# A change to a kernel

A Trainium2 kernel in raw Bass. Each change is traced through the code before it is run; then its result is given, and at the end why.

## The inputs

From the reference program:

~~~python
kernel_name = 'mk_decoder_postln_d1_seqx_r2_0a5fe8'
~~~

The reference program's inputs, by name, type and shape:

~~~text
x: float32 [16, 256, 512]
ctx_1024: float32 [16, 256, 512]
L0_attn_norm_w: float32 [512]
L0_attn_in_proj_w: float32 [2320, 512]
L0_attn_conv_w: float32 [1280, 4]
L0_attn_conv_b: float32 [1280]
L0_attn_dt_bias: float32 [16]
L0_attn_A_log: float32 [16]
L0_attn_D: float32 [16]
L0_attn_ssm_norm_w: float32 [1024]
L0_attn_out_proj_w: float32 [512, 1024]
L0_attn_post_norm_w: float32 [512]
L0_attn_gate_w: float32 [1376, 512]
L0_attn_up_w: float32 [1376, 512]
L0_attn_down_w: float32 [512, 1376]
L0_xattn_Wq: float32 [512, 512]
L0_xattn_bq: float32 [512]
L0_xattn_Wk: float32 [512, 512]
L0_xattn_bk: float32 [512]
L0_xattn_Wv: float32 [512, 512]
L0_xattn_bv: float32 [512]
L0_xattn_Wo: float32 [512, 512]
L0_xattn_bo: float32 [512]
L0_ffn_w1: float32 [2048, 512]
L0_ffn_b1: float32 [2048]
L0_ffn_w2: float32 [512, 2048]
L0_ffn_b2: float32 [512]
~~~

## The kernel

This version passes the check below. Parts that the changes do not touch are left out, as marked.

~~~python
import concourse.bass as bass
from concourse import mybir
from contextlib import ExitStack
F32 = mybir.dt.float32
F32R = mybir.dt.float32r
F16 = mybir.dt.float16
F8 = mybir.dt.float8e4
ALU = mybir.AluOpType
ACT = mybir.ActivationFunctionType
AX = mybir.AxisListType
P = 128
BATCH, SEQ, DM = 16, 256, 512
TOK = BATCH * SEQ
NT = 512
NP = TOK // NT
TT = NT // P
KD = DM // P
# ... lines 18 to 23 left out
RMS_EPS, LN_EPS = 1e-6, 1e-5
# ... lines 25 to 28 left out
HG = DM // P
HF = 4 * DM
KF = HF // P
# ... lines 32 to 41 left out
def step_0(i):
    return isinstance(i, int) and i == 0
def final(i):
    return isinstance(i, int) and i == NP - 1
def steps(eng, main):
    main(0)
    with eng.Fori(1, NP - 1) as i:
        main(i)
    main(NP - 1)
# ... lines 51 to 85 left out
class Shared:
    def __init__(self, nc, sem):
        sb = Place(nc, "sh")
        sb.start(ROOM)
        self.xf = sb("xf", [P, TT, DM])
# ... lines 91 to 96 left out
        self.junk = sb("junk", [P, DM], mybir.dt.bfloat16)
# ... lines 98 to 103 left out
class Weights:
# ... lines 105 to 108 left out
        last = {}
# ... lines 110 to 163 left out
    def by_pool(self, pool, upto):
        G = self.nc.gpsimd
        for p in self.pieces[self.pool_next:upto]:
            pool.wait_ge(*p["hi_at"])
            G.tensor_tensor(p["lo"], p["staged"], p["hi"].bitcast(F32), ALU.subtract).then_inc(self.su.pool_lo, 1)
# ... lines 169 to 172 left out
AT_COLS = (("bq", HG), ("bk", HG), ("bv", DM), ("bo", DM), ("qscale", 1))
QM_COLS = (("b1", KF), ("b2", DM))
# ... lines 175 to 184 left out
def stage_mixer(nc, sem, su, sh, ps, x, h1, inp):
# ... lines 186 to 188 left out
    sb = Place(nc, "mx")
# ... lines 190 to 194 left out
    wout_hi, wout_lo = sb("wout_hi", [P, KI, DM], F32R), sb("wout_lo", [P, KI, DM], F32R)
# ... lines 196 to 206 left out
    xr = sb("xr", [P, TT, DM])
# ... lines 208 to 223 left out
    stats, mv = sb("stats", [P, 2, 6]), sb("mv", [P, 2, 2])
# ... lines 225 to 230 left out
    xf, u_hi, u_lo, ident, eps, mhalf, junk, ms, rs0, rs = (
        sh.xf, sh.u_hi, sh.u_lo, sh.ident, sh.rms_eps, sh.mhalf, sh.junk, sh.ms, sh.rs0, sh.rs)
    Y, BC, MISC = ps[4], ps[5:7], ps[7]
    CB = [ps[5], ps[6]] + [ps[n % 4] for n in range(2, NCONV)]
    def win(o, e):
        if o < DI:
            return wz_hi, wz_lo, slice(o, e)
        return wx_hi, wx_lo, slice(o - DI, e - DI)
# ... lines 239 to 253 left out
    names = ("bn x0 xr st dtp dtc dtt in G dat bc zp xt y out ss a nab ee u ln c rec c2 sp dt dta da dah dal "
# ... lines 255 to 258 left out
    def ahead(i):
        return isinstance(i, int) and i == NP - 1
# ... lines 261 to 264 left out
    def x_bank(c):
        return ps[2 + c] if c < 2 else MISC
    def sync(sp):
        xs, hs = tokens(x), tokens(h1)
        def main(i):
# ... lines 270 to 275 left out
            if final(i):
                sp.wait_ge(s["sl"], NCONV * NP)
                sp.wait_ge(s["G"], NP)
# ... lines 279 to 291 left out
    def scalar(act):
        A = nc.scalar.activation
        d = {k: v[:, :, :] for k, v in dts.items()}
        def square(i, t):
# ... lines 296 to 298 left out
            A(junk[:, :], xf[:, t, :], ACT.Square, scale=DM ** -0.5, accum_out=ms[:, t:t + 1]).then_inc(s["sq"], 1)
        def norm(i, t):
            act.wait_ge(s["r"], i + 1)
            A(xf[:, t, :], xf[:, t, :], ACT.Copy, scale=rs[:, t:t + 1]).then_inc(s["un"], 1)
# ... lines 303 to 308 left out
        def first(i):
            for t, waste in ((1, junk[:, :]), (2, zs[0][:, :])):
                act.wait_ge(*((s["x0"], 16) if t == 1 else (s["xf"], 16)))
                A(waste, xf[:, t, :], ACT.Square, scale=DM ** -0.5, accum_out=ms[:, t:t + 1]).then_inc(s["sq"], 1)
            norm(i, 0)
# ... lines 314 to 326 left out
        def silu(i, n):
            c = CH[n]
            act.wait_ge(s["cv"], 3 * NCONV * i + 3 * (n + 1))
            if n == 0:
                at(act, s["G"], i)
# ... lines 332 to 337 left out
        def zsilu(i, c):
# ... lines 339 to 341 left out
            A(zs[c % 2][:, :], MISC[:, :], ACT.Silu).then_inc(s["z"], 1)
        def take_dt(i):
            act.wait_ge(s["dtp"], i + 1)
            A(cT[:, :], MISC[:, :], ACT.Copy).then_inc(s["dtc"], 1)
# ... lines 346 to 356 left out
        def main(i):
# ... lines 358 to 372 left out
            for n in range(2, NCONV - 1):
                if n == NCONV - 4:
                    act.wait_ge(s["G"], i + 1)
                    at(act, s["M"], 2 * NH * i)
                    A(g0[:, :], MISC[:, :], ACT.Copy).then_inc(s["Ge"], 1)
# ... lines 378 to 387 left out
            for j in range(KI):
# ... lines 389 to 395 left out
                if j in (5, 6):
                    norm(i + 1, 2 * j - 10)
                    norm(i + 1, 2 * j - 9)
# ... lines 399 to 422 left out
    def gpsimd(pool):
        G = nc.gpsimd.tensor_tensor
        def first(i):
            at(pool, s["un"], TT * i)
            pool.wait_ge(s["sq"], TT * i + TT - 2)
            G(rs0[:, :], ms[:, :], eps[:, :], ALU.add).then_inc(s["r0"], 1)
            pool.wait_ge(s["r0"], i + 1)
            G(rs[:, :], rs0[:, :], mhalf[:, :], ALU.pow).then_inc(s["r"], 1)
        def add_squares(i, j):
            pool.wait_ge(s["gs"], 2 * KI * i + 2 * j + 2)
            at(pool, s["acc"], 7 * i + j - 1)
            G(acc[:, :], acc[:, :], sq[:, :], ALU.add).then_inc(s["acc"], 1)
        def main(i):
# ... lines 436 to 439 left out
            for h in range(NH):
                pool.wait_ge(s["sc"], NH * i + h + 1)
                G(m0[h % 4][:, :], m0[h % 4][:, :], g0[:, :], ALU.mult).then_inc(s["M"], 1)
                G(m1[h % 4][:, :], m1[h % 4][:, :], g1[:, :], ALU.mult).then_inc(s["M"], 1)
# ... lines 444 to 452 left out
            G(rg[:, :], v0[:, :], mhalf[:, :], ALU.pow).then_inc(s["rg"], 1)
            if not final(i):
                pool.wait_ge(s["xr"], 16 * i + 16)
            for n, t in () if final(i) else enumerate(OUT):
                pool.wait_ge(s["ho"], TT * i + n + 1)
                G(xr[:, t, :], xr[:, t, :], m0[t][:, :], ALU.add).then_inc(s["h1"], 1)
        pool.wait_ge(su.dve, dve_0 + 4)
        pool.wait_ge(s["r0"], 1)
        G(rs[:, :], rs0[:, :], mhalf[:, :], ALU.pow).then_inc(s["r"], 1)
        steps(pool, main)
    def vector(dve):
        V = nc.vector
# ... lines 465 to 471 left out
        def first(i):
            V.memset(eps[:, :], RMS_EPS).then_inc(su.dve, 1)
            V.memset(mhalf[:, :], -0.5).then_inc(su.dve, 1)
            V.memset(sh.ln_eps[:, :], LN_EPS).then_inc(su.dve, 1)
# ... lines 476 to 478 left out
            for n, t in enumerate((0, TT - 1)):
                dve.wait_ge(*((s["x0"], 16) if t == 0 else (s["xf"], 16)))
                V.bn_stats(stats[:, n, :], xf[:, t, :]).then_inc(s["bn"], 1)
                dve.wait_ge(s["bn"], 3 * n + 1)
                V.bn_aggr(mv[:, n, :], stats[:, n, :]).then_inc(s["bn"], 1)
                dve.wait_ge(s["bn"], 3 * n + 2)
                V.scalar_tensor_tensor(ms[:, t:t + 1], mv[:, n, 0:1], mv[:, n, 0:1], mv[:, n, 1:2], ALU.mult,
                                       ALU.add).then_inc(s["bn"], 1)
            dve.wait_ge(s["sq"], 2)
            dve.wait_ge(s["bn"], 6)
            V.tensor_scalar(rs0[:, :], ms[:, :], RMS_EPS, None, ALU.add).then_inc(s["r0"], 1)
# ... lines 490 to 499 left out
            V.tensor_tensor(w_dt[:, :, :], w_hi[:, :, cut].bitcast(F32), w_lo[:, :, cut].bitcast(F32), ALU.add).then_inc(su.dve, 1)
# ... lines 501 to 506 left out
        def conv(i, n):
# ... lines 508 to 511 left out
            for back in range(1, DCONV):
                if back > 1:
                    dve.wait_ge(s["cv"], 3 * NCONV * i + 3 * n + back - 1)
                V.scalar_tensor_tensor(dst[:, :, back:SEQ], src[:, :, 0:SEQ - back], conv_w[:, c, 3 - back:4 - back],
                                       dst[:, :, back:SEQ], ALU.mult, ALU.add).then_inc(s["cv"], 1)
        def scan(i, h):
# ... lines 518 to 522 left out
            V.tensor_tensor_scan(m0[h % 4][:, :], bank[:, :], eye0[:, :], 0.0, ALU.mult, ALU.add)
            V.tensor_tensor_scan(m1[h % 4][:, 0:P], bank[:, P:SEQ], ident[:, :], 0.0, ALU.mult, ALU.add)
            V.tensor_tensor_scan(m1[h % 4][:, P:2 * P], bank[:, SEQ + P:2 * SEQ], ident[:, :], 0.0, ALU.mult,
                                 ALU.add).then_inc(s["sc"], 1)
# ... lines 527 to 538 left out
        def dt_first(i):
            dve.wait_ge(s["dtt"], i + 1)
            V.tensor_tensor(d["a"], MISC[:, 0:TT * NH].rearrange("p (t h) -> p t h", h=NH), dt_bias[:, :, :],
                            ALU.add).then_inc(s["a"], 1)
            dve.wait_ge(s["a"], i + 1)
            V.scalar_tensor_tensor(d["nab"], d["a"], -1.0, d["a"], ALU.mult, ALU.min).then_inc(s["nab"], 1)
        def dt_second(i):
            dve.wait_ge(s["ee"], i + 1)
            V.tensor_scalar(d["u"], d["ee"], 1.0, None, ALU.add).then_inc(s["u"], 1)
            dve.wait_ge(s["u"], i + 1)
            V.scalar_tensor_tensor(d["c"], d["u"], -1.0, d["ee"], ALU.add, ALU.subtract).then_inc(s["c"], 1)
            V.reciprocal(d["rec"], d["u"]).then_inc(s["rec"], 1)
        def dt_third(i):
# ... lines 552 to 558 left out
            V.scalar_tensor_tensor(d["dt"], d["a"], 0.0, d["sp"], ALU.max, ALU.add).then_inc(s["dt"], 1)
# ... lines 560 to 563 left out
        def main(i):
# ... lines 565 to 599 left out
            for j in range(KI):
# ... lines 601 to 610 left out
                V.scalar_tensor_tensor(xc[:, j, :], xc[:, j, :], d_col[:, j:j + 1], Y[:, :], ALU.mult,
                                       ALU.add).then_inc(s["t"], 1)
# ... lines 613 to 630 left out
            V.tensor_scalar(v0[:, :], Y[:, 0:TT], 1.0 / DI, RMS_EPS, ALU.mult, ALU.add).then_inc(s["sse"], 1)
# ... lines 632 to 637 left out
            for t in range(TT) if final(i) else ():
                V.scalar_tensor_tensor(xr[:, t, :], ps[t][:, :], rg[:, t:t + 1], xr[:, t, :], ALU.mult,
                                       ALU.add).then_inc(s["h1"], 1)
        first(0)
        steps(dve, main)
    def tensor(pe):
        T = nc.tensor
# ... lines 645 to 655 left out
        def first(i):
            pe.wait_ge(su.dve, dve_0 + 6)
            for n in range(IDLE):
                T.matmul(MISC[:, :], daT[:, 0:P], daT[:, :], start=True, stop=True)
            for k in range(KD):
                turn(i, k)
        def project(bank, e, also=None):
# ... lines 663 to 677 left out
        def z_in(i, c):
# ... lines 679 to 686 left out
            project(MISC, E_Z + P * c).then_inc(s["zp"], 1)
# ... lines 688 to 731 left out
        def dt_in(i):
# ... lines 733 to 738 left out
            for u in (u_hi, u_lo):
                for k in range(KD):
                    last = T.matmul(MISC[CW * k:CW * (k + 1), :], w_dt[:, k, :], u[:, k, :].bitcast(F32), start=u is u_hi,
                                    stop=u is u_lo)
            last.then_inc(s["dtp"], 1)
        def turn_dt(i):
            for t in range(TT):
                last = T.matmul(MISC[:, NH * t:NH * t + NH], cT[:, P * t:P * t + P], sel_dt, start=True, stop=True)
            last.then_inc(s["dtt"], 1)
        def main(i):
# ... lines 749 to 766 left out
            for b in range(2):
                o = SEQ * b
                T.matmul(MISC[:, o:o + SEQ], bT[:, o:o + P], cT[:, o:o + SEQ], start=True, stop=True)
                last = T.matmul(BC[1][:, P * b:P * b + P], bT[:, o + P:o + SEQ], cT[:, o + P:o + SEQ], start=True, stop=True)
            last.then_inc(s["G"], 1)
# ... lines 772 to 815 left out
def residual_statistics(nc, dve, s, i, r, stats, mv):
    for t in range(TT):
        dve.wait_ge(s["res"], TT * i + t + 1)
        nc.vector.bn_stats(stats[:, t, :], r[:, t, :]).then_inc(s["bn"], 1)
    for t in range(TT):
        dve.wait_ge(s["res"], TT)
        dve.wait_ge(s["bn"], TT * i + TT)
        nc.vector.bn_aggr(mv[:, t, :], stats[:, t, :]).then_inc(s["mv"], 1)
def residual_norm(nc, dve, s, i, r, stats, mv, rstd, out):
    residual_statistics(nc, dve, s, i, r, stats, mv)
    dve.wait_ge(s["rstd"], i + 1)
    for t in range(TT):
        nc.vector.tensor_scalar(out[:, t, :], r[:, t, :], mv[:, t, 0:1], rstd[:, t:t + 1], ALU.subtract,
                                ALU.mult).then_inc(s["ln"], 1)
def residual_rstd(nc, pool, s, i, mv, var, rstd, eps, mhalf):
    at(pool, s["ln"], TT * i)
    pool.wait_ge(s["mv"], TT * i + TT)
    nc.gpsimd.tensor_tensor(var[:, :], mv[:, :, 1], eps[:, :], ALU.add).then_inc(s["var"], 1)
    pool.wait_ge(s["var"], i + 1)
    nc.gpsimd.tensor_tensor(rstd[:, :], var[:, :], mhalf[:, :], ALU.pow).then_inc(s["rstd"], 1)
def stage_gated_mlp(nc, sem, su, sh, ps, prev, x, h1, x1, inp):
    me = Stage()
    smalls, dve_0 = su.stage(smalls=0, dves=0)
    sb = Place(nc, "gm")
# ... lines 840 to 848 left out
    def down_of(c):
        dn_hi[c], dn_lo[c] = sb(f"dn_hi{c}", [P, DM], F32R), sb(f"dn_lo{c}", [P, DM], F32R)
# ... lines 851 to 860 left out
    r = sb("r", [P, TT, DM])
    sb.start(SEG[5])
    xr = sb("xr", [P, TT, DM])
# ... lines 864 to 870 left out
    stats, mv = sb("stats", [P, TT, 6]), sb("mv", [P, TT, 2])
    var, rstd = sb("var", [P, TT]), sb("rstd", [P, TT])
# ... lines 873 to 893 left out
    B = NP
    names = "hr xr st gt up dn sg m mh ml hx res bn mv var rstd ln".split()
# ... lines 896 to 902 left out
    def norm(dve, i, t):
        dve.wait_ge(s["rstd"], i + 1)
        nc.vector.tensor_scalar(r[:, t, :], r[:, t, :], mv[:, t, 0:1], rstd[:, t:t + 1], ALU.subtract,
                                ALU.mult).then_inc(s["ln"], 1)
    me.store, me.norm = store, norm
    def sync(sp):
        xs, hs, os = tokens(x), tokens(h1), tokens(x1)
        def main(i):
# ... lines 911 to 916 left out
            if final(i):
                me.nxt.load_small(sp)
                sp.wait_ge(s["hx"], TT * NP)
# ... lines 920 to 924 left out
                sp.wait_ge(s["ml"], KM * NP)
# ... lines 926 to 929 left out
        sp.wait_ge(prev.s["st"], 16 * NP)
        sp.wait_ge(*wt.lows())
        steps(sp, main)
    def scalar(act):
        A = nc.scalar.activation
        def stats_norm(i):
            act.wait_ge(s["xf"], 16 * (i + B) + 16)
            for t in range(TT):
                act.wait_ge(s["sq"], TT * (i + B) + t - 2)
                A(junk[:, :], hf[:, t, :], ACT.Square, scale=DM ** -0.5, accum_out=ms[:, t:t + 1]).then_inc(s["sq"], 1)
# ... lines 940 to 957 left out
        def main(i):
# ... lines 959 to 961 left out
            for j in range(KM):
                if step_0(i):
                    if j == 0:
                        act.wait_ge(prev.s["out"], KI * NP)
                    elif j == 2:
                        act.wait_ge(prev.s["st"], 16 * NP)
# ... lines 968 to 991 left out
    def gpsimd(pool):
        G = nc.gpsimd.tensor_tensor
        def first(i):
            pool.wait_ge(s["un"], TT * (i + B))
            pool.wait_ge(s["sq"], TT * (i + B) + TT - 2)
            G(rs0[:, :], ms[:, :], rms_eps[:, :], ALU.add).then_inc(s["r0"], 1)
            pool.wait_ge(s["r0"], i + B + 1)
            G(rs[:, :], rs0[:, :], mhalf[:, :], ALU.pow).then_inc(s["r"], 1)
        def main(i):
            pool.wait_ge(s["xr"], 16 * i + 16)
            pool.wait_ge(s["hr"], 16 * i + 16)
            for t in range(TT):
                G(r[:, t, :], r[:, t, :], xr[:, t, :], ALU.add).then_inc(s["hx"], 1)
# ... lines 1005 to 1009 left out
            residual_rstd(nc, pool, s, i, mv, var, rstd, ln_eps, mhalf)
        steps(pool, main)
    def vector(dve):
        V = nc.vector
# ... lines 1014 to 1028 left out
        def main(i):
            if step_0(i):
                wt.low(dve, split_by(0))
            for j in range(KM):
                product(i, j)
                if j == 0 and not step_0(i):
                    for t in range(TT):
                        me.norm(dve, i - 1, t)
                if step_0(i):
                    if j == 2:
                        dve.wait_ge(prev.s["st"], 16 * NP)
# ... lines 1040 to 1055 left out
            for t in range(TT):
                V.tensor_tensor(r[:, t, :], ps[t][:, :], r[:, t, :], ALU.add).then_inc(s["res"], 1)
            residual_statistics(nc, dve, s, i, r, stats, mv)
        steps(dve, main)
    def tensor(pe):
        T = nc.tensor
        def turn(i, k):
            if k == 0:
                if isinstance(i, int) and i == NP:
# ... lines 1065 to 1074 left out
        def project(bank, way, j, n):
            hi, lo, cut = gu_hi[j // 4], gu_lo[j // 4], slice(P * (j % 4), P * (j % 4) + n)
# ... lines 1077 to 1080 left out
        def gate_up(i, j):
# ... lines 1082 to 1084 left out
            if step_0(i) and j == 1:
                pe.wait_ge(prev.s["sse"], NP)
# ... lines 1087 to 1090 left out
        def down(i, j):
            n = rows(j)
            if j == 0 and step_0(i):
                pe.wait_ge(prev.s["h1"], TT * NP)
            elif j == 0:
                pe.wait_ge(s["res"], TT * i)
# ... lines 1097 to 1118 left out
def stage_attention(nc, sem, su, sh, ps, prev, x1, x2, inp):
# ... lines 1120 to 1123 left out
    sb = Place(nc, "at")
    w = {}
    def weight_of(n):
        w[n] = (sb(f"{n}_hi", [P, KD, DM], F32R), sb(f"{n}_lo", [P, KD, DM], F32R))
# ... lines 1128 to 1148 left out
    v = sb("v", [P, TT, DM])
# ... lines 1150 to 1153 left out
    r = sb("r", [P, TT, DM])
# ... lines 1155 to 1159 left out
    stats, mv = sb("stats", [P, TT, 6]), sb("mv", [P, TT, 2])
    var, rstd = sb("var", [P, TT]), sb("rstd", [P, TT])
    part = columns(cols, AT_COLS)
    bq, bk, bv, bo, qscale = (part[n] for n in ("bq", "bk", "bv", "bo", "qscale"))
    xf, u_hi, u_lo, ident, eps, mhalf = sh.xf, sh.u_hi, sh.u_lo, sh.ident, sh.ln_eps, sh.mhalf
    SC, PT, O, AB = ps[0:4], ps[4], ps[5], ps[6:8]
    B = 2 * NP
    pieces = []
    def weight(n, g):
        if n in ("wq", "wk"):
            e = slice(P * g, P * g + P)
# ... lines 1171 to 1179 left out
    names = ("cf xr st chi clo proj phi pout S nm e pt pte pv ou rinv rhi rlo rt rte rb on "
             "ohi olo hx res bn mv var rstd ln").split()
# ... lines 1182 to 1220 left out
    def before(i, slot, more=True):
# ... lines 1222 to 1258 left out
        V = nc.vector
# ... lines 1260 to 1264 left out
    me.projected = before(NP - 1, AHEAD) + TT
    me.load_small, me.load_context, me.constants = load_small, load_context, constants
    me.context_high, me.context_low = context_high, context_low
    def sync(sp):
# ... lines 1269 to 1272 left out
        def main(i):
            sp.wait_ge(prev.s["st"], 16 * NP - 16 if step_0(i) else 16 * NP)
# ... lines 1275 to 1279 left out
            if final(i):
                sp.wait_ge(s["clo"], KD * NP)
# ... lines 1282 to 1284 left out
            if step_0(i):
                prev.store(sp, NP - 1)
# ... lines 1287 to 1293 left out
        sp.wait_ge(s["st"], 16 * (NP - 1))
# ... lines 1295 to 1297 left out
        store(NP - 1)
    def scalar(act):
# ... lines 1300 to 1329 left out
        def round_out(i, g):
            act.wait_ge(s["on"], HG * i + g + 1)
            at(act, s["proj"], 0 if step_0(i) else before(i, 8) + 1)
            if step_0(i) and g == 0:
                act.wait_ge(prev.s["st"], 16 * NP)
# ... lines 1335 to 1340 left out
                    take_rT(*turn_in(i, n))
                exp(i, n, 1)
                if n in TURN:
                    split_u(i + 1, TURN[n][0])
                if has(i, 2 * n, more):
                    round_qk(i, 2 * n)
                elif ahead(i, 2 * n) is not None:
                    me.nxt.relu(act, 0, ahead(i, 2 * n), bank(i, 2 * n))
                exp(i, n, 2)
                if n == 0 and not step_0(i):
                    heads_out(i - 1, HG - 1)
                elif n % 2 == 0 and n > 0:
                    heads_out(i, n // 2 - 1)
                if more and n in CTX:
                    context_high(act, i + 1, CTX[n][0])
                if not more and n == 3:
                    act.wait_ge(s["proj"], before(i, 4) + 1)
                    act.wait_ge(su.small, me.nxt.smalls)
                    me.nxt.wt.high(act, 1)
                exp(i, n, 3)
                if step_0(i):
                    wt.high(act, 13 + n)
                if n in TURN:
                    split_u(i + 1, TURN[n][1])
                if more and n in CTX:
                    context_high(act, i + 1, CTX[n][1])
                if out_in(i, n):
                    round_out(*out_in(i, n))
                if has(i, 2 * n + 1, more):
                    round_qk(i, 2 * n + 1)
                elif ahead(i, 2 * n + 1) is not None:
                    me.nxt.relu(act, 0, ahead(i, 2 * n + 1), bank(i, 2 * n + 1))
                if not more and n >= 3:
                    me.nxt.wt.high(act, min(2 * n - 3, 8) if n < 7 else 10)
        act.wait_ge(su.dve, dve_0 + 4)
        for n, slot in enumerate(FIRST):
            wt.high(act, 8 if n < 3 else 2 * n + 2)
            round_qk(-1, slot)
        steps(act, main)
        take_rT(NP - 1, (HG - 1,))
        heads_out(NP - 1, HG - 1)
        round_out(NP - 1, HG - 1)
        me.nxt.relu(act, 0, SL - NEXT, AB[1])
    def gpsimd(pool):
        G = nc.gpsimd.tensor_tensor
        def normed(i):
            residual_rstd(nc, pool, s, i, mv, var, rstd, eps, mhalf)
            pool.wait_ge(s["mv"], TT)
            pool.wait_ge(s["rstd"], i + 1)
            for t in range(TT):
                nc.gpsimd.tensor_scalar(r[:, t, :], r[:, t, :], mv[:, t, 0:1], rstd[:, t:t + 1], ALU.subtract,
                                        ALU.mult).then_inc(s["ln"], 1)
        def out_low(i, g):
            pool.wait_ge(s["ohi"], HG * i + g + 1)
            G(o_lo[:, g, :], o[:, g, :], o_hi[:, g, :].bitcast(F32), ALU.subtract).then_inc(s["olo"], 1)
        def main(i):
            if not step_0(i):
                out_low(i - 1, 2)
                out_low(i - 1, 3)
            if not final(i):
                for k in range(KD):
                    context_low(pool, i + 1, k)
            out_low(i, 0)
            if not step_0(i):
                normed(i - 1)
# ... lines 1406 to 1411 stand in the diff
        pool.wait_ge(su.small, smalls)
        steps(pool, main)
        out_low(NP - 1, HG - 1)
        normed(NP - 1)
    def vector(dve):
        V = nc.vector
        def split_u(i, k):
            dve.wait_ge(s["uhi"], KD * (i + B) + k + 1)
            V.tensor_tensor(u_lo[:, k, :], turned(k)[:, :], u_hi[:, k, :].bitcast(F32), ALU.subtract).then_inc(s["ulo"], 1)
        def take(i, slot):
            name, g = what(i, slot)
            if name == "o":
                dve.wait_ge(s["proj"], before(i, slot) + 1)
                residual(i - 1, g, bank(i, slot))
            elif name == "v":
                dve.wait_ge(s["proj"], before(i, slot) + 1)
                V.tensor_tensor(v[:, g, :], bank(i, slot)[:, :], bv, ALU.add).then_inc(s["pout"], 1)
            else:
                lo, hi, bias = (q_lo, q_hi, bq) if name == "q" else (k_lo, k_hi, bk)
                dve.wait_ge(s["phi"], rounded(i, slot) + 1)
                V.scalar_tensor_tensor(lo[:, g, :], bank(i, slot)[:, :], bias[:, g:g + 1], hi[:, g, :].bitcast(F32), ALU.add,
                                       ALU.subtract).then_inc(s["pout"], 1)
        def residual(i, t, src):
            dve.wait_ge(s["hx"], TT * i + t + 1)
            V.tensor_tensor(r[:, t, :], src[:, :], r[:, t, :], ALU.add).then_inc(s["pout"], 1)
        def statistics(i, t, count):
            dve.wait_ge(s["pout"], count)
            V.bn_stats(stats[:, t, :], r[:, t, :]).then_inc(s["bn"], 1)
        def gather(i):
            for t in range(TT):
                dve.wait_ge(s["pout"], TT)
                dve.wait_ge(s["bn"], TT * i + t + 1)
                V.bn_aggr(mv[:, t, :], stats[:, t, :]).then_inc(s["mv"], 1)
        def row_max(i, n, h):
            dve.wait_ge(s["S"], QS * i + n + 1)
            V.tensor_reduce(nm[:, 4 * n + h, :], SC[h][:, :].rearrange("p (t k) -> p t k", t=2), AX.X, ALU.max,
                            negate=True).then_inc(s["nm"], 1)
        def take_pT(i, n, h):
            dve.wait_ge(s["pt"], 4 * QS * i + 4 * n + h + 1)
            at(dve, s["pv"], QS * i + n)
            V.tensor_copy(pT[:, h, :, :].rearrange("p b q -> p (b q)"), PT[:, :]).then_inc(s["pte"], 1)
        def columns_of(groups, o=0):
            return slice(o + 4 * groups[0], o + 4 * groups[-1] + 4)
        def invert(i, groups):
            hi = columns_of(groups)
            dve.wait_ge(s["e"], 8 * QS * i + 16 * (groups[-1] + 1))
            V.reciprocal(rinv[:, :, hi], sums[:, :, hi]).then_inc(s["rinv"], 1)
        def halves(i, groups):
            hi, lo = columns_of(groups), columns_of(groups, AH)
            dve.wait_ge(s["rinv"], turns(i, groups) + 1)
            V.tensor_copy(r_hl[:, :, hi], rinv[:, :, hi]).then_inc(s["rhi"], 1)
            dve.wait_ge(s["rhi"], turns(i, groups) + 1)
            V.tensor_tensor(r_hl[:, :, lo], rinv[:, :, hi], r_hl[:, :, hi].bitcast(F32), ALU.subtract).then_inc(s["rlo"], 1)
        def normalise(i, g):
            dve.wait_ge(s["rb"], HG * i + g + 1)
            dve.wait_ge(s["ou"], HG * i + g + 1)
            V.tensor_tensor(o[:, g, :], AB[0][:, :], o[:, g, :], ALU.mult).then_inc(s["on"], 1)
        def main(i):
            more = not final(i)
            for n in range(QS):
                row_max(i, n, 0)
                row_max(i, n, 1)
                if n > 0:
                    take_pT(i, n - 1, 3)
                elif not step_0(i):
                    take_pT(i - 1, QS - 1, 3)
                row_max(i, n, 2)
                row_max(i, n, 3)
                if n in TURN:
                    split_u(i + 1, TURN[n][0])
                if has(i, 2 * n, more):
                    take(i, 2 * n)
                take_pT(i, n, 0)
                if step_0(i):
                    if n < TT:
                        wt.low(dve, 13 + n)
                elif n in (3, 4, 5):
                    t = (0, 1, 3)[n - 3]
# ... lines 1490 to 1497 stand in the diff
                    gather(i - 1)
                if spread_in(i, n):
                    normalise(*spread_in(i, n))
                elif n in TURN:
                    split_u(i + 1, TURN[n][1])
                whole = {2 * groups[-1] + 1: groups for groups in parts(i)}.get(n)
                if whole:
                    invert(i, whole)
                take_pT(i, n, 2)
                if whole:
                    halves(i, whole)
                if has(i, 2 * n + 1, more):
                    take(i, 2 * n + 1)
                if not more and n == 2:
                    me.nxt.constants(dve)
                elif not more and n >= 3:
                    me.nxt.wt.low(dve, min(2 * n - 5, 8))
        for n, slot in enumerate(FIRST):
            wt.low(dve, 8 if n < 3 else 2 * n + 2)
            take(-1, slot)
        steps(dve, main)
        n = NP - 1
        take_pT(n, QS - 1, 3)
        normalise(n, HG - 1)
        me.nxt.wt.low(dve, 10)
        for t in range(TT):
            dve.wait_ge(s["proj"], before(n, AHEAD) + t + 1)
            residual(n, t, LATE[t])
        for t in range(TT):
            statistics(n, t, before(n, AHEAD) + t + 1)
        gather(n)
    def tensor(pe):
        T = nc.tensor
        def turn(i, k):
            if k == 0:
                pe.wait_ge(s["xf"], 16 * (i + B) + 16)
            for t in range(TT):
                ins = T.transpose(turned(k)[:, P * t:P * t + P], xf[:, t, P * k:P * k + P], ident[:, :])
            ins.then_inc(s["T"], 1)
        def project(i, slot, half):
            name, g = what(i, slot)
            out = bank(i, slot)
            early = isinstance(i, int) and i < 0
            if half == 0:
                if early:
                    at(pe, s["pout"], before(i, slot) - 3)
                    pe.wait_ge(*wt.lows(slot - AHEAD))
                else:
                    pe.wait_ge(s["pout"], before(i, slot) - 1)
                    if step_0(i) and slot in (0, 4):
                        pe.wait_ge(*wt.lows(10 if slot == 0 else 11))
                if name == "o" and g == 0:
                    pe.wait_ge(*wt.lows(15))
                    pe.wait_ge(s["olo"], HG * i)
            if name == "q" and g == 0:
                pe.wait_ge(s["ulo"], KD * (i + 1 + B) + 2 * half + 2)
            elif name == "k" and g == 0:
                pe.wait_ge(s["clo"], KD * (i + 1) + 2 * half + 2)
            a, e = w[f"w{name}"], slice(P * g, P * g + P)
            hi, lo = {"q": (u_hi, u_lo), "k": (c_hi, c_lo), "v": (c_hi, c_lo), "o": (o_hi, o_lo)}[name]
            for k in range(2 * half, 2 * half + 2):
                if name in ("q", "k"):
                    last = mm3(nc, out[:, :], a[0][:, k, e], a[1][:, k, e], hi[:, k, :], lo[:, k, :], k == 0, k == KD - 1)
                else:
                    last = mm3(nc, out[:, :], hi[:, k, e], lo[:, k, e], a[0][:, k, :], a[1][:, k, :], k == 0, k == KD - 1)
            if half == 1:
                last.then_inc(s["proj"], 1)
        def scores(i, n):
# ... lines 1566 to 1574 left out
            for t in range(2):
                for part, (a, c) in enumerate(((q_hi, k_hi), (q_hi, k_lo), (q_lo, k_hi))):
                    for h in range(4):
                        rows = slice(AD * h, AD * h + AD)
# ... lines 1579 to 1601 left out
        def turn_r(i, groups):
            pe.wait_ge(s["rlo"], turns(i, groups) + 1)
# ... lines 1604 to 1609 left out
        def main(i):
            more = not final(i)
            for n in range(QS):
# ... lines 1613 to 1631 left out
                if turn_in(i, n):
                    if ahead(i, 2 * n):
                        pe.wait_ge(me.nxt.s["h8"], ahead(i, 2 * n))
# ... lines 1635 to 1650 left out
                    elif n in TURN:
                        pe.wait_ge(s["ulo"], KD * (i + 1 + B) + TURN[n][0] + 1)
                    project(i, 2 * n + 1, 0)
                elif ahead(i, 2 * n + 1) is not None:
                    if turn_in(i, n):
                        pe.wait_ge(s["rte"], turns(*turn_in(i, n)) + 1)
                    at(pe, me.nxt.s["h8"], ahead(i, 2 * n + 1) - 1)
                    me.nxt.chunk(pe, 0, ahead(i, 2 * n + 1), bank(i, 2 * n + 1), 0)
                turn_p(i, n, 1)
                if spread_in(i, n):
                    if ahead(i, 2 * n) is not None:
                        pe.wait_ge(me.nxt.s["h8"], ahead(i, 2 * n) + 1)
                    pe.wait_ge(s["pout"], before(i, 2 * n + 1, more))
                    spread(*spread_in(i, n))
                elif n in TURN:
                    pe.wait_ge(s["pout"], before(i, 2 * n + 1))
                    turn(i + 1, TURN[n][1])
                if has(i, 2 * n + 1, more):
                    project(i, 2 * n + 1, 1)
                elif ahead(i, 2 * n + 1) is not None:
                    me.nxt.chunk(pe, 0, ahead(i, 2 * n + 1), bank(i, 2 * n + 1), 1)
                turn_p(i, n, 2)
                pe.wait_ge(s["e"], 8 * QS * i + 8 * n + 8)
                if n + 1 < QS:
                    scores(i, n + 1)
                elif more:
                    scores(i + 1, 0)
        for slot in FIRST:
            project(-1, slot, 0)
            project(-1, slot, 1)
        pe.wait_ge(prev.s["res"], TT * NP)
        scores(0, 0)
        steps(pe, main)
        n = NP - 1
        def late(g):
            pe.wait_ge(s["olo"], HG * n + g + 1)
            for t in range(TT):
                last = mm3(nc, LATE[t][:, :], o_hi[:, g, P * t:P * t + P], o_lo[:, g, P * t:P * t + P],
                           w["wo"][0][:, g, :], w["wo"][1][:, g, :], g == 0, g == HG - 1)
                if g == HG - 1:
                    last.then_inc(s["proj"], 1)
        turn_p(n, QS - 1, 3)
        pe.wait_ge(s["pout"], before(n, AHEAD))
        pe.wait_ge(s["on"], HG * n + HG - 1)
        late(0)
        values(n, QS - 1)
        pe.wait_ge(me.nxt.s["h8"], SL - NEXT)
        turn_r(n, (HG - 1,))
        late(1)
        pe.wait_ge(s["on"], HG * n + HG - 1)
        spread(n, HG - 1)
        late(2)
        me.nxt.chunk(pe, 0, SL - NEXT, AB[1])
        late(3)
    me.sync, me.scalar, me.gpsimd, me.vector, me.tensor = sync, scalar, gpsimd, vector, tensor
    return me
def stage_quantised_mlp(nc, sem, su, sh, ps, prev, x2, out, inp):
    me = Stage()
    smalls, dve_0 = su.stage(smalls=1, dves=2)
    sb = Place(nc, "qm")
    w1_hi, w1_lo = [None] * KF, [None] * KF
    def first_of(n0, n1):
        for c in range(n0, n1):
            w1_hi[c], w1_lo[c] = sb(f"w1_hi{c}", [P, KD, P], F32R), sb(f"w1_lo{c}", [P, KD, P], F32R)
    sb.start(SEG[0])
    first_of(0, 8)
# ... lines 1717 to 1723 stand in the diff
    slots = [sb(f"stage{n}", [P, DM]) for n in range(8)]
    sb.start(SEG[2])
    first_of(8, 10)
    h8 = sb("h8", [P, KF, NT], F8)
    sb.start(SEG[3])
    y16 = sb("y16", [P, TT, DM], F16)
    sb.start(SEG[4])
    r = sb("r", [P, TT, DM])
    first_of(12, 16)
    w2q = sb("w2q", [P, KF, DM], F8)
    first_of(10, 12)
    part = columns(cols, QM_COLS)
    b1, b2 = part["b1"], part["b2"]
    xf, u_hi, u_lo, ident, eps, mhalf = sh.xf, sh.u_hi, sh.u_lo, sh.ident, sh.ln_eps, sh.mhalf
    pieces = [(inp["w1T"].rearrange("(k p) e -> p k e", p=P)[:, :, P * c:P * c + P], w1_hi[c][:, :, :],
               w1_lo[c][:, :, :], None) for c in range(KF)]
    pieces += [(inp["w2T"][P * c:P * c + P, :], w2q[:, c, :], None, None) for c in range(KF)]
    me.wt = wt = Weights(nc, su, [t[:, :] for t in slots], pieces, lambda n: n % 8)
    HB, YB, MISC = ps[4:7], ps[0:4], ps[7]
    B = 3 * NP
    EARLY = 8
    names = "xr st h h8 y y16 res bn mv var rstd ln".split()
    s = {**sh.s, **{k: sem(f"qm_{k}") for k in names}}
    me.s, me.smalls = s, smalls
    def load_small(sp):
        sp.dma_start(cols[:, :], inp["qm_cols"]).then_inc(su.small, 16)
    def load_tokens(sp, i):
        sp.wait_ge(s["T"], KD * (i + B) + KD)
        sp.dma_start(xf[:, :, :], tokens(x2)[i + 1]).then_inc(s["xf"], 16)
    def constants(dve):
        dve.wait_ge(su.small, smalls)
        nc.vector.tensor_copy(b2h[:, :], b2).then_inc(su.dve, 1)
        dve.wait_ge(su.dve, dve_0 + 1)
        nc.vector.tensor_copy(b2, b2h[:, :]).then_inc(su.dve, 1)
    def chunk(pe, i, c, bank, half=None):
        if half != 1:
            if step_0(i):
                pe.wait_ge(*wt.lows(c))
            if c == 0:
                pe.wait_ge(s["ulo"], KD * (i + B) + KD)
        for k in range(KD) if half is None else range(2 * half, 2 * half + 2):
            last = mm3(nc, bank[:, :], w1_hi[c][:, k, :], w1_lo[c][:, k, :], u_hi[:, k, :], u_lo[:, k, :], k == 0, k == KD - 1)
        if half != 0:
            last.then_inc(s["h"], 1)
    def relu(act, i, c, bank):
        act.wait_ge(s["h"], KF * i + c + 1)
        nc.scalar.activation(h8[:, c, :], bank[:, :], ACT.Relu, bias=b1[:, c:c + 1], saturate=False).then_inc(s["h8"], 1)
    me.load_small, me.constants, me.chunk, me.relu, me.load_tokens = load_small, constants, chunk, relu, load_tokens
    def sync(sp):
        xs, os = tokens(x2), tokens(out)
        def main(i):
            at(sp, s["st"], 16 * i)
            if step_0(i):
                wt.load(sp, len(pieces))
                sp.wait_ge(prev.s["proj"], prev.projected)
            else:
                sp.wait_ge(prev.s["st"], 16 * NP)
            sp.dma_start(r[:, :, :], xs[i]).then_inc(s["xr"], 16)
            if not step_0(i) and not final(i):
                load_tokens(sp, i)
            for t in range(TT) if final(i) else ():
                sp.wait_ge(s["ln"], TT * i + t + 1)
                sp.dma_start(os[i][:, t, :], r[:, t, :]).then_inc(s["st"], 16)
            if not final(i):
                sp.wait_ge(s["ln"], TT * i + TT)
                sp.dma_start(os[i], r[:, :, :]).then_inc(s["st"], 16)
        steps(sp, main)
        sp.wait_ge(s["st"], 16 * (NP - 1) + 16 * TT)
    def scalar(act):
        A = nc.scalar.activation
        h_count = act.alloc_register("qm_h_count")
        act.reg_mov(h_count, KF + 1)
        def split(i, k):
            if k == 0:
                act.wait_ge(s["h"], KF * i)
            act.wait_ge(s["T"], KD * (i + B) + k + 1)
            A(u_hi[:, k, :], MISC[:, :], ACT.Copy).then_inc(s["uhi"], 1)
        def main(i):
            at(act, s["y"], TT * i)
            for c in range(EARLY if step_0(i) else 0, KF):
                n = c - EARLY
                if step_0(i) and n < 2:
                    wt.high(act, 13 + 3 * n)
                wait_count(act, s["h"], KF * i + c + 1, h_count, 1)
                A(h8[:, c, :], HB[c % 3][:, :], ACT.Relu, bias=b1[:, c:c + 1], saturate=False).then_inc(s["h8"], 1)
                if step_0(i) and n >= 2:
                    wt.high(act, min(13 + 3 * n, 2 * KF))
            if not final(i):
                for k in range(KD):
                    split(i + 1, k)
        act.wait_ge(su.small, smalls)
        steps(act, main)
    def gpsimd(pool):
        G = nc.gpsimd.tensor_tensor
        def main(i):
            if not final(i):
# ... lines 1820 to 1829 stand in the diff
        V = nc.vector
        def split(i, k):
            dve.wait_ge(s["uhi"], KD * (i + B) + k + 1)
            V.tensor_tensor(u_lo[:, k, :], MISC[:, :], u_hi[:, k, :].bitcast(F32), ALU.subtract).then_inc(s["ulo"], 1)
        def statistics(i, t):
            dve.wait_ge(s["res"], TT * i + t + 1)
            V.bn_stats(stats[:, t, :], r[:, t, :]).then_inc(s["bn"], 1)
            dve.wait_ge(s["bn"], TT * i + t + 1)
            V.bn_aggr(mv[:, t, :], stats[:, t, :]).then_inc(s["mv"], 1)
        def norm(i, t):
# ... lines 1840 to 1848 stand in the diff
                at(dve, s["res"], TT * i)
                V.tensor_tensor(y16[:, t, :], YB[t][:, :], b2[:, :], ALU.add).then_inc(s["y16"], 1)
                dve.wait_ge(s["y16"], TT * i + t + 1)
# ... lines 1852 to 1863 stand in the diff
    def tensor(pe):
        T = nc.tensor
        most, all_of = pe.alloc_register("qm_h8_most"), pe.alloc_register("qm_h8_all")
        pe.reg_mov(most, 2 * KF - 2)
        pe.reg_mov(all_of, 2 * KF)
        def turn(i, k):
            if k == 0:
                pe.wait_ge(s["xf"], 16 * (i + B) + 16)
            else:
                pe.wait_ge(s["ulo"], KD * (i + B) + k)
            for t in range(TT):
                ins = T.transpose(MISC[:, P * t:P * t + P], xf[:, t, P * k:P * k + P], ident[:, :])
            ins.then_inc(s["T"], 1)
        def main(i):
            for c in range(EARLY if step_0(i) else 0, KF):
                at(pe, s["h8"], KF * i + max(c - 2, 0))
                chunk(pe, i, c, HB[c % 3])
            if not final(i):
                turn(i + 1, 0)
            at(pe, s["y16"], TT * i)
            if step_0(i):
# ... lines 1885 to 1890 stand in the diff
                    if t == 0 and step_0(i):
                        pe.wait_ge(*wt.highs(KF + c))
                    last = T.matmul(YB[t][:, :], h8[:, c, P * t:P * t + P], w2q[:, c, :], start=(c == 0),
                                    stop=(c == KF - 1))
                last.then_inc(s["y"], 1)
                if not final(i) and t + 1 < KD:
                    turn(i + 1, t + 1)
        steps(pe, main)
    me.sync, me.scalar, me.gpsimd, me.vector, me.tensor = sync, scalar, gpsimd, vector, tensor
    return me
def const_arrays():
    import numpy as np
    eye = np.eye(P, dtype=np.float32)
    zero = np.zeros_like(eye)
    sel = np.concatenate([np.eye(NH, dtype=np.float32)] * 2)
    sel4 = np.concatenate([np.repeat(np.eye(AH, dtype=np.float32), AD, axis=1)] * 2)
    sel_dt = np.tile(np.concatenate([np.zeros((P // KD - NH, NH), np.float32), np.eye(NH, dtype=np.float32)]), (KD, 1))
    sel4 = np.concatenate([sel4, np.zeros((P - 2 * AH, HG * P), np.float32)])
    return {"sel4": sel4, "qscale": np.full((P, 1), AD ** -0.5, np.float32), "ident": eye, "eye0": np.concatenate([eye, zero, eye, zero], axis=1), "sel": sel, "sel_dt": sel_dt}
def build(nc, inp, out):
    with ExitStack() as ctx:
        def sem(name):
            return ctx.enter_context(nc.semaphore(name))
        su, sh = Counts(sem), Shared(nc, sem)
        ps = [ctx.enter_context(nc.psum_tensor(f"ps{b}", [P, 512], F32)) for b in range(8)]
        h1 = nc.dram_tensor("h1_scratch", (TOK, DM), F32, kind="Internal").ap()
        x1 = nc.dram_tensor("x1_scratch", (TOK, DM), F32, kind="Internal").ap()
        x2 = nc.dram_tensor("x2_scratch", (TOK, DM), F32, kind="Internal").ap()
        mx = stage_mixer(nc, sem, su, sh, ps, inp["x"], h1, inp)
        gm = stage_gated_mlp(nc, sem, su, sh, ps, mx, inp["x"], h1, x1, inp)
        at = stage_attention(nc, sem, su, sh, ps, gm, x1, x2, inp)
        qm = stage_quantised_mlp(nc, sem, su, sh, ps, at, x2, out, inp)
        stages = (mx, gm, at, qm)
        mx.nxt, gm.nxt, at.nxt = gm, at, qm
        block = ctx.enter_context(nc.Block())
        @block.sync
        def _(sp):
            for stage in stages:
                stage.sync(sp)
        @block.scalar
        def _(act):
            for stage in stages:
                stage.scalar(act)
        @block.gpsimd
        def _(pool):
            for stage in stages:
                stage.gpsimd(pool)
        @block.vector
        def _(dve):
            for stage in stages:
                stage.vector(dve)
        @block.tensor
        def _(pe):
            for stage in stages:
                stage.tensor(pe)
def kernel(**inputs):
    import numpy as np
    import concourse.bacc as bacc
    from concourse.bass_utils import run_bass_kernel_spmd as run
    def rows(a, n):
        return np.ascontiguousarray(np.asarray(a).reshape(n, P).T)
    def spread(a, copies=1):
        return np.broadcast_to(np.tile(np.asarray(a), copies), (P, np.asarray(a).size * copies))
    n = {k: np.asarray(v) for k, v in inputs.items()}
    const = const_arrays()
    small = {
# ... lines 1957 to 1965 left out
        "b1": rows(n["L0_ffn_b1"], KF), "b2": spread(n["L0_ffn_b2"]),
# ... lines 1967 to 1969 left out
    arrays = {
        "x": n["x"].reshape(TOK, DM),
        "ctxT": n["ctx_1024"].reshape(TOK, DM).T,
# ... lines 1973 to 1986 left out
    out = nc.dram_tensor("out_0", (TOK, DM), F32, kind="ExternalOutput").ap()
    build(nc, ins, out)
    r = run(nc, [given], core_ids=[0])
    return r.results[0]["out_0"].reshape(BATCH, SEQ, DM)
~~~

## The check

Each version is built for the chip and then run in the instruction-level simulator with its race detector on. The run must end, and the outputs must be finite and agree with the reference within bounds. A version can fail by a data race, a semaphore race, a deadlock, NaN or inf, wrong values, a read of memory that it has not written, or a refusal by the build. The simulator fills memory that was never written with NaN and refuses most reads of bytes that still belong to an earlier tile.

## Change 1, to the kernel above

~~~diff
--- before.py
+++ after.py
@@ -1406,6 +1406,8 @@
             out_low(i, 1)
             if final(i):
                 out_low(i, 2)
+            if step_0(i):
+                pool.wait_ge(s["rlo"], 2)
             pool.wait_ge(s["xr"], 16 * i + 16)
             for t in range(TT):
                 G(r[:, t, :], r[:, t, :], bo[:, :], ALU.add).then_inc(s["hx"], 1)
@@ -1490,8 +1492,8 @@
                     statistics(i - 1, t, before(i, 5 + t) + 1)
                 take_pT(i, n, 1)
                 if step_0(i):
-                    if n < TT:
-                        prev.norm(dve, NP - 1, n)
+                    if n in (0, 1, 2, 4):
+                        prev.norm(dve, NP - 1, min(n, TT - 1))
                 elif n == 4:
                     statistics(i - 1, 2, before(i, 7) + 1)
                 elif n == 5:
@@ -1717,7 +1719,7 @@
     sb.start(SEG[1] - 4096)
     cols = sb("cols", [P, width_of(QM_COLS)])
     b2h = sb("b2h", [P, DM], F16)
-    stats, mv = sb("stats", [P, TT, 6]), sb("mv", [P, TT, 2])
+    stats, mv = sb("stats", [P, TT + 1, 6]), sb("mv", [P, TT, 2])
     var, rstd = sb("var", [P, TT]), sb("rstd", [P, TT])
     assert sb.offset <= SEG[1]
     sb.start(SEG[1])
@@ -1820,10 +1822,7 @@
                 residual_rstd(nc, pool, s, i, mv, var, rstd, eps, mhalf)
                 return
             for t in range(TT):
-                n = i + t + 1
-                pool.wait_ge(s["mv"], TT * i + t + 1)
-                G(var[:, t:t + 1], mv[:, t, 1:2], eps[:, t:t + 1], ALU.add).then_inc(s["var"], 1)
-                pool.wait_ge(s["var"], n)
+                pool.wait_ge(s["var"], i + t + 1)
                 G(rstd[:, t:t + 1], var[:, t:t + 1], mhalf[:, t:t + 1], ALU.pow).then_inc(s["rstd"], 1)
         steps(pool, main)
     def vector(dve):
@@ -1840,9 +1839,31 @@
             dve.wait_ge(s["rstd"], i + t + 1)
             V.tensor_scalar(r[:, t, :], r[:, t, :], mv[:, t, 0:1], rstd[:, t:t + 1], ALU.subtract,
                             ALU.mult).then_inc(s["ln"], 1)
+        def add_eps(i, t):
+            dve.wait_ge(s["mv"], TT * i + t + 1)
+            V.tensor_scalar(var[:, t:t + 1], mv[:, t, 1:2], LN_EPS, None, ALU.add).then_inc(s["var"], 1)
+        def last_block(i):
+            t, n = TT - 1, TT * i + TT
+            for half in range(2):
+                e = slice(DM // 2 * half, DM // 2 * (half + 1))
+                dve.wait_ge(s["y"], n + half)
+                V.tensor_tensor(y16[:, t, e], YB[t][:, e], b2[:, e], ALU.add).then_inc(s["y16"], 1)
+                dve.wait_ge(s["y16"], n + half)
+                V.tensor_tensor(r[:, t, e], y16[:, t, e], r[:, t, e], ALU.add).then_inc(s["res"], 1)
+                dve.wait_ge(s["res"], n + half)
+                V.bn_stats(stats[:, t + half, :], r[:, t, e]).then_inc(s["bn"], 1)
+                if half == 0:
+                    norm(i, t - 1)
+            dve.wait_ge(s["bn"], n + 1)
+            V.bn_aggr(mv[:, t, :], stats[:, t:t + 2, :]).then_inc(s["mv"], 1)
+            add_eps(i, t)
+            norm(i, t)
         def main(i):
             dve.wait_ge(s["xr"], 16 * i + 16)
             for t in range(TT):
+                if final(i) and t == TT - 1:
+                    last_block(i)
+                    return
                 if not final(i):
                     split(i + 1, t)
                 dve.wait_ge(s["y"], TT * i + t + 1)
@@ -1852,12 +1873,10 @@
                 V.tensor_tensor(r[:, t, :], y16[:, t, :], r[:, t, :], ALU.add).then_inc(s["res"], 1)
                 if final(i):
                     statistics(i, t)
+                    add_eps(i, t)
                     if t > 0:
                         norm(i, t - 1)
-            if final(i):
-                norm(i, TT - 1)
-            else:
-                residual_norm(nc, dve, s, i, r, stats, mv, rstd, r)
+            residual_norm(nc, dve, s, i, r, stats, mv, rstd, r)
         wt.low(dve, len(pieces))
         dve.wait_ge(su.dve, dve_0 + 2)
         steps(dve, main)
@@ -1885,6 +1904,14 @@
                 pe.wait_ge(prev.s["bn"], TT * NP)
             wait_count(pe, s["h8"], KF * i + KF - 2, most, KF)
             for t in range(TT):
+                if final(i) and t == TT - 1:
+                    for half in range(2):
+                        e = slice(DM // 2 * half, DM // 2 * (half + 1))
+                        for c in range(KF):
+                            last = T.matmul(YB[t][:, e], h8[:, c, P * t:P * t + P], w2q[:, c, e], start=(c == 0),
+                                            stop=(c == KF - 1))
+                        last.then_inc(s["y"], 1)
+                    return
                 for c in range(KF):
                     if t == 0 and c == KF - 2:
                         wait_count(pe, s["h8"], KF * i + KF, all_of, KF)
~~~

### Trace

1. The hunks, in order.
 - Attention, Pool: at step 0 a wait `s["rlo"]` >= 2 before `bo` is added to `r`.
 - Attention, Vector: the four `prev.norm` calls of step 0 move from n = 0..3 to n = 0, 1, 2, 4.
 - Quantised MLP, placement: `stats` goes from [P, 4, 6] to [P, 5, 6].
 - Quantised MLP, Pool, final step: the epsilon add and its `mv` wait are removed; only the `var` wait and the pow remain.
 - Quantised MLP, Vector: new `add_eps` and `last_block`; the final step uses `last_block` for `t == TT - 1` and returns.
 - Quantised MLP, Tensor: for the final step and t = 3, the 512 columns of `YB[3]` become two groups of 256, each incrementing `y`.

2. The `rlo` wait. Could Pool wait for something that needs Pool? `rlo` is incremented by `halves`, once per entry of `parts(i)`, at n = 2*groups[-1]+1. The last group index is 3, so the last entry falls at n = 7 at the latest. Pool at step 0 has already issued `context_low` and `out_low(0, 0)`, `out_low(0, 1)`. What it holds back is `hx`, which `residual(i - 1, ...)` reads on Vector for the preceding step. If step 0 produces two entries, Vector reaches them without `hx`. The definition of `parts` is left out; the printed lines show no cycle.

3. The moved norm. n = 0, 1, 2, 4 gives `min(n, 3)` = 0, 1, 2, 3, so each block is normalised once and `ln` still gains four. Could the delay close a cycle? `round_out(0, 0)` on ScalarE waits `prev.s["st"]` >= 16*NP, which needs the last store and so the norm at n = 4. That norm sits behind `take_pT(0, 4, 1)`, which needs `exp(0, 4, 1)`. A `round_out(0, 0)` at n = 3 would therefore hang, and one at n = 4 would not, because it follows `exp(i, n, 3)`. `round_out` needs `on`, then `rb`, then the reciprocals of its group. With groups 0 and 1 inverted together at n = 3, it falls after n = 3. `out_in` and `parts` are left out, so this stays a small residual risk.

4. Space for `stats`. From SEG[1] - 4096: `cols` has 16 + 512 = 528 floats, 2112 bytes; `b2h` 1024; `stats` 120; `mv` 32; `var` 16; `rstd` 16. The sum is 3320 bytes before any rounding, under 4096. The assert holds.

5. Pool's removed `mv` wait. NP = 8, so the final i is 7. Steps 0..6 give `var` seven increments from Pool itself through `residual_rstd`. Pool now waits `var` >= 8, 9, 10, 11. Could the eighth come before the first seven? Vector's `add_eps(7, 0)` comes after `residual_norm(6)`, which waits `rstd` >= 7, and each `rstd` increment follows Pool's own `var` wait. So the values 8..11 come only from Vector. `add_eps` waits `mv` >= 29 + t, so the removed wait is carried through. Overwriting `var` is ordered by `rstd` >= 7. Overwriting `rstd` is ordered too: Vector's main starts on `xr` >= 128, and that load follows the store's wait on `ln` >= 28. This closes.

6. Operands of `add_eps`. `V.tensor_scalar(..., LN_EPS, None, ALU.add)` has one fp32 immediate and a [P, 1] SBUF input. `LN_EPS` is a module constant. The value is the same variance plus 1e-5. Legal.

7. Counts in `last_block`, i = 7, t = 3, n = 32. Tensor has given `y` = 31 after t = 2; its halves give 32 and 33, matching `n + half`. `y16` goes 31 to 32 and 33, `res` likewise, `bn` likewise. The aggregate waits `bn` >= 33 and reads `stats[:, 3:5, :]`, both written here, with equal counts of 256. `mv` becomes 32, `add_eps` waits 32, `var` becomes 11, `norm(7, 3)` waits `rstd` >= 11. `norm(7, 2)` runs in half 0 and waits 10, which Pool provides from `add_eps(7, 2)`. `ln` reaches 32 for SP. No hang here, and the return skips the shared `residual_norm` only on the final step.

8. Accumulation across the two groups. `e` is columns 0:256, then 256:512, of `YB[3]`. `YB = ps[0:4]`, and each `ps` tensor is [P, 512] fp32, which is 2048 bytes: exactly one bank. The second group's `start=(c == 0)` clears the accumulate bits of the whole bank, but the first group is finished and only bits are cleared, not data. The values survive.

9. Concurrent access to that bank. Does anything keep TensorE from writing `YB[3]` while VectorE reads it? Tensor's loop is `for half in range(2)`, 16 matmuls, `last.then_inc(s["y"], 1)`, then at once the 16 matmuls of half 1. No wait stands between the halves. Vector's half 0 does `dve.wait_ge(s["y"], 32)` and then `V.tensor_tensor(y16[:, t, e], YB[t][:, e], b2[:, e], ALU.add)`, a PSUM read of columns 0:256 in all 128 partitions. At `y` = 32 the half-1 matmuls are already queued behind and write columns 256:512 of the same bank, same partitions.

10. Whether disjoint columns save it. The Trainium skill's PSUM page states that a TensorE write and a VectorE access to one bank and quadrant at the same time raise a collision, also at disjoint columns, and that the hardware does not arbitrate; ordering must be by bank. Before the change Vector read `YB[3]` only after the whole bank's last matmul, and the matmuls for other t went to other banks. Here 16 matmuls of 256 columns can run on against a 256-column read. Nothing in the printed lines orders the pair.

11. Weighing. The counts, space, the `var` handover and the accumulation bits close. The moved norm and the `rlo` wait leave a minor risk in lines left out. The unordered read of `YB[3]` against half 1's writes is certain from the printed lines, and the check counts a PSUM bank conflict as a data race. The forecast is a data race in the final step's last block.

Verdict before the run: it fails with a data race (chance of passing: 17 in 100).

### Result

The version failed with a data race.

~~~text
PsumBankConflict: PSUM bank conflict (core 0): DVE READ(ps3) and the earlier PE WRITE(ps3) both use PSUM bank 3, partitions 0-31, and nothing orders them: the earlier instruction is PE instruction #14056 and engine DVE is only synchronized with PE instructions through #14040.
Prior Instruction I-12810 :  PE Matmult out=[dt.float32@ps3_set+256:[[512, 128], [1, 256]]] in=[dt.float8e4@qm_w2q_253_set+7936:[[8192, 128], [1, 256]], dt.float8e4@qm_h8_242_set+8064:[[8192, 128], [1, 128]]] start_tensor_calc=False stop_tensor_calc=True tile_size=(128, 128) tile_position=(0, 0)  update:S[qm_y]++1
Current Instruction I-6047 : DVE TensorTensor wait:S[qm_y]>=32 out=[dt.float16@qm_y16_243_set+1536:[[2048, 128], [1, 256]]] in=[dt.float32@ps3_set:[[512, 128], [1, 256]], dt.float32@qm_cols_224_set+16:[[528, 128], [1, 256]]] op=AluOpType.add  update:S[qm_y16]++1
~~~

## Trying a fix

Step 9 found this fault. `ps3` is `YB[3]`; `S[qm_y]>=32` covers PE only through #14040, half 0's last matmul, while #14056, sixteen later, ends half 1 at `ps3_set+256`. Half 1 needs another bank, and `MISC` is idle in the final step.

~~~diff
--- before.py
+++ after.py
@@ -1848,5 +1848,5 @@
                 e = slice(DM // 2 * half, DM // 2 * (half + 1))
                 dve.wait_ge(s["y"], n + half)
-                V.tensor_tensor(y16[:, t, e], YB[t][:, e], b2[:, e], ALU.add).then_inc(s["y16"], 1)
+                V.tensor_tensor(y16[:, t, e], (YB[t], MISC)[half][:, e], b2[:, e], ALU.add).then_inc(s["y16"], 1)
                 dve.wait_ge(s["y16"], n + half)
                 V.tensor_tensor(r[:, t, e], y16[:, t, e], r[:, t, e], ALU.add).then_inc(s["res"], 1)
@@ -1909,5 +1909,5 @@
                         e = slice(DM // 2 * half, DM // 2 * (half + 1))
                         for c in range(KF):
-                            last = T.matmul(YB[t][:, e], h8[:, c, P * t:P * t + P], w2q[:, c, e], start=(c == 0),
+                            last = T.matmul((YB[t], MISC)[half][:, e], h8[:, c, P * t:P * t + P], w2q[:, c, e], start=(c == 0),
                                             stop=(c == KF - 1))
                         last.then_inc(s["y"], 1)
~~~

Half 1 writes and is read in `ps[7]`, so Vector's read of `ps[3]` meets no later write. TensorE's wait for `ulo` >= 128 at c = 0 of the final step follows both engines' last reads of `MISC`, and no turn follows there. No count or space changes. The remaining risk is a hidden fault in the two-part aggregation or in a semaphore handover. Chance of passing: 90 in 100.

The patched version passed the check.

The pass confirms that the two halves in separate banks are ordered well enough for the check and that values agree; the patched version was not run on a chip. The patch cures the fault, keeps the split and its overlap, and gives up only the idle `ps[7]`. The forecast's "last reads of `MISC`" are those of `split(7, 3)`: VectorE's half 1 now reads it once more, after `y` >= 33. Another bank was not the only way to order the pair: a TensorE wait for `y16` >= 32 before half 1 would also keep its writes behind VectorE's read of half 0, but it would give up the overlap with that read. That variant was not run.

## Why change 1 failed

The deciding rule is on the PSUM page of the Trainium skill: two engines must be ordered by bank and 32-partition quadrant, and disjoint columns do not help.

In the kernel before change 1, each `YB[t]` had a single group of `KF` matmuls per step, and its `y` increment came with the group's last write to the bank.

A run on a chip would be expected to go wrong: the page says the collision raises an error and that colliding reads mostly get wrong data. Not run on a chip.

The trace in hindsight. Steps 9 and 10 decided it, and both hold.

Steps 2 and 3 rested on left-out lines, `parts` and `out_in`. The patched version keeps the `rlo` wait and the moved norm, so the simulator settles that neither hangs there. It likewise ran the `stats` placement, the `var` handover and the split statistics of steps 4 to 7. Step 8's same-bank `start` is not settled by that pass, since the repair puts half 1 in another bank; its argument rests on the skill's rule that only bits are cleared.

To carry over. When one PSUM accumulation is split by columns so that another engine can read the first part early, check that the later part's matmuls write another bank or are ordered against that read; disjoint columns of one bank and quadrant do not separate two engines.
